# A change to a kernel

A Trainium2 kernel in raw Bass. Each change is traced through the code before it is run; then its result is given, and at the end why.

## The inputs

From the reference program:

~~~python
kernel_name = 'mk_flamingo_gated_d2_seqx_r8_b286d2'
~~~

The reference program's inputs, by name, type and shape:

~~~text
x: float32 [4, 256, 128]
ctx_512: float32 [4, 512, 64]
g_xattn: float32 [2]
g_ffn: float32 [2]
L0_xattn_Wk: float32 [128, 128]
L0_xattn_bk: float32 [128]
L0_xattn_Wq: float32 [128, 128]
L0_xattn_bq: float32 [128]
L0_xattn_Wv: float32 [128, 128]
L0_xattn_bv: float32 [128]
L0_xattn_Wck: float32 [64, 128]
L0_xattn_bck: float32 [128]
L0_xattn_Wcq: float32 [128, 128]
L0_xattn_bcq: float32 [128]
L0_xattn_Wcv: float32 [64, 128]
L0_xattn_bcv: float32 [128]
L0_xattn_Wp: float32 [128, 128]
L0_xattn_bp: float32 [128]
L0_ffn_gate_w: float32 [8, 128]
L0_ffn_wi_gate: float32 [8, 512, 128]
L0_ffn_wi_up: float32 [8, 512, 128]
L0_ffn_wo: float32 [8, 128, 512]
L1_xattn_Wq: float32 [128, 128]
L1_xattn_bq: float32 [128]
L1_xattn_Wk: float32 [64, 128]
L1_xattn_bk: float32 [128]
L1_xattn_Wv: float32 [64, 128]
L1_xattn_bv: float32 [128]
L1_ffn_Wg: float32 [8, 128]
L1_ffn_bg: float32 [8]
L1_ffn_w1: float32 [8, 256, 128]
L1_ffn_w2: float32 [8, 128, 128]
~~~

## The kernel

This version passes the check below. Parts that the changes do not touch are left out, as marked.

~~~python
from contextlib import ExitStack
import concourse.bass as bass
from concourse import mybir
F32 = mybir.dt.float32
BF16 = mybir.dt.bfloat16
U32 = mybir.dt.uint32
ALU = mybir.AluOpType
ACT = mybir.ActivationFunctionType
AX = mybir.AxisListType
P = 128
BANK = 512
EPS = 1e-5
CAPACITY_FACTOR = 1.25
NEG = -1.0e30
Q_PART = (0, 0, 0, 1, 1, 2)
K_PART = (0, 1, 2, 0, 1, 0)
B_Q, B_CQ, B_K = range(3)
def flamingo_gated_kernel(nc, a, out):
    B, S, D = a["x"].shape
    SC, DC = a["ctx_512"].shape[1:]
    H = 16
    HD = D // H
    SCALE = float(HD) ** -0.5
    NT = B * S // P
    QT = S // P
    NC = B * SC // P
    CT = SC // P
    TOK = B * S
    E = a["L0_ffn_gate_w"].shape[0]
    NF0 = a["L0_ffn_wi_gate"].shape[1] // P
    NF1 = a["L1_ffn_w1"].shape[1] // 2 // P
    CAPACITY = max(int(TOK / E * CAPACITY_FACTOR), 1)
    assert D == P and QT == 2 and CT == 4 and NF1 == 1 and NF0 == 4 and E == 8 and HD == 8
    PAIR, PAR = H // 2, 2
    ROWS = HD * len(Q_PART)
    ROWS_M = ROWS + 3
    QW = 2 * S
    KW = S + SC
    XW = QW + KW
    HA = HD + 1
    QUAD = 4
    NPT = 2 * 3 * QUAD
    RING = 3
    ctx = ExitStack()
    with ctx:
        def sb(name, shape, dt=F32):
            return ctx.enter_context(nc.sbuf_tensor(name, shape, dt))
        def sem(name):
            return ctx.enter_context(nc.semaphore(name))
# ... lines 50 to 53 left out
        w_v = sb("w_v", [P, D])
        w_p = sb("w_p", [P, D])
        w_ck = sb("w_ck", [DC + 1, D])
        w_cv = sb("w_cv", [DC + 1, D])
        w1_q = sb("w1_q", [P, D])
        w1_k = sb("w1_k", [DC + 1, D])
        w1_v = sb("w1_v", [DC + 1, D])
        w_perm = sb("w_perm", [P, 4, D])
        b_perm = sb("b_perm", [3, D])
        b_rows = sb("b_rows", [3, D])
        b1_row = sb("b1_row", [1, D])
        b_col = sb("b_col", [P, 3])
        b1_col = sb("b1_col", [P, 1])
        b_v = sb("b_v", [DC + 1, D])
        b_p = sb("b_p", [P, D])
        b_g = sb("b_g", [P, E])
        gates = sb("gates", [P, 4])
        tanh_g = sb("tanh_g", [P, 4])
        gw_rows = sb("gw_rows", [E, 2, D])
        gw_t = sb("gw_t", [P, 2, E])
        ident = sb("ident", [P, P])
# ... lines 75 to 85 left out
        h_t = sb("h_t", [P, TOK])
        c_t = sb("c_t", [DC + 1, NC * P])
        qk = sb("qk", [P, 2, XW])
        qk_r = sb("qk_r", [P, 2, XW])
        parts = sb("parts", [P, B, 3, XW], BF16)
        qcat = sb("qcat", [P, RING, PAR, PAIR, QW], BF16)
        kcat = sb("kcat", [P, RING, PAIR, KW], BF16)
        v_aug = sb("v_aug", [P, NT + NC, H, HA])
        N_P_PARTS = RING * 3 * XW // (2 * BANK)
        N_P_MORE = NPT - 2 * (2 * XW // BANK) - N_P_PARTS
        p_more = sb("p_more", [P, N_P_MORE * BANK])
        p_slots = [x.rearrange("p (s n) -> p s n", n=BANK)[:, i, :]
                   for x, m in ((qk[:, :, :].rearrange("p s n -> p (s n)"), 2 * XW // BANK),
                                (qk_r[:, :, :].rearrange("p s n -> p (s n)"), 2 * XW // BANK),
                                (parts[:, 0:RING].rearrange("p b c n -> p (b c n)")[:, 0:N_P_PARTS * 2 * BANK]
                                 .bitcast(F32), N_P_PARTS),
                                (p_more[:, :], N_P_MORE)) for i in range(m)]
# ... lines 103 to 106 left out
        nmax_t = sb("nmax_t", [2 * PAR * 3 * PAIR // 2, 2, S], BF16)
        o_sb = sb("o_sb", [P, 2, 2 * QT, QUAD, HA])
        o_rec = sb("o_rec", [P, 2, 2 * QT, QUAD])
        o_n = sb("o_n", [P, 2, 2 * QT, QUAD, HD])
        y_sb, y_t = h_sb, h_t
        x1_sb = sb("x1_sb", [P, NT, D])
        c_sb = x1_sb[:, :, :].rearrange("p t (u d) -> p (t u) d", d=DC)
        lg = sb("lg", [P, NT, E])
        top = sb("top", [P, NT, 8])
# ... lines 116 to 125 left out
        NRAW = 2
        def q_place(slot, first, n):
            return qcat[:, slot].rearrange("p a b n -> p (a b n)").bitcast(F32)[:, first:first + n]
        def k_place(slot, first, n):
            return kcat[:, slot].rearrange("p b n -> p (b n)").bitcast(F32)[:, first:first + n]
# ... lines 131 to 143 left out
        psum = ctx.enter_context(nc.psum_tensor("psum", [P, 8 * BANK], F32))
        def bank(i, n=1):
            return psum[:, i * BANK:(i + n) * BANK]
        in_x = sem("in_x")
        in_ctx = sem("in_ctx")
        in_w = sem("in_w")
        in_late = sem("in_late")
        consts = sem("consts")
        zero_in = [sem(f"zero_in{n}") for n in range(RING)]
        ones_in = [sem(f"ones_in{n}") for n in range(RING)]
        perm_in = sem("perm_in")
        tanh_in = sem("tanh_in")
        stats_in = [sem(f"stats_in{i}") for i in range(4)]
        rstd_in = [sem(f"rstd_in{i}") for i in range(4)]
        h_in = [sem(f"h_in{i}") for i in range(4)]
        job_done = sem("job_done")
        job_act = sem("job_act")
        job_dve = sem("job_dve")
        high_in = sem("high_in")
        rest_in = sem("rest_in")
        mid_in = sem("mid_in")
        parts_in = sem("parts_in")
        cat_in = [sem(f"cat_in{n}") for n in range(B)]
        cat_pool = sem("cat_pool")
        s1_full = sem("s1_full")
        s1_free = sem("s1_free")
        split_in = sem("split_in")
        mrow_in = [sem(f"mrow_in{n}") for n in range(2 * B)]
        s2_full = sem("s2_full")
        p_in = sem("p_in")
        masked = sem("masked")
        pv_done = sem("pv_done")
        ot_in = sem("ot_in")
        o_full = sem("o_full")
        o_clear = sem("o_clear")
        o_taken = sem("o_taken")
        rec_in = sem("rec_in")
        y_in = sem("y_in")
# ... lines 182 to 212 left out
        sc1_full = sem("sc1_full")
        nm1_in = sem("nm1_in")
        p1_in = sem("p1_in")
        p1t_full = sem("p1t_full")
        p1t_in = sem("p1t_in")
        o1_full = sem("o1_full")
        stored = sem("stored")
        dve_step = sem("dve_step")
        act_step = sem("act_step")
        pool_step = sem("pool_step")
        def linker(eng, s):
            count = [0]
            def link(ins):
                count[0] += 1
                ins.then_inc(s, 1)
                eng.wait_ge(s, count[0])
            return link
        jobs = [("ct", i, "act") for i in range(NC // 4)] + [("bias", 0, "act")]
        for b in range(B):
            jobs += [("xt", b // 2, "dve")] * (b % 2 == 0)
            jobs += [("q", b, "act"), ("k", b, "act"), ("ck", b, "act"), ("v", b, "act"), ("cv", b, "act")]
        def job_at(kind, index):
            return [j for j, (k, i, _) in enumerate(jobs) if (k, i) == (kind, index)][0]
        def taken_count(j):
            return sum(e == jobs[j][2] for _, _, e in jobs[:j + 1])
        def wait_taken(eng, j):
            eng.wait_ge(job_dve if jobs[j][2] == "dve" else job_act, taken_count(j))
        NPART = 2 * B
        PP = PAIR // 2
        def units_of(part):
            first = PP * (part % 2)
            u = [("cross", part, t, pair) for t in range(QT) for pair in range(first, first + PP)]
            u += [("late", part, 1, g) for g in range(first // 2, (first + PP) // 2)]
            return u + [("early", part, 0, first // 4)]
        TURN_LAG = 3
        N1 = len(units_of(0))
        pass1 = []
        for n in range(NPART):
            u = units_of(n)
            if n:
# ... lines 253 to 255 left out
        turn_at = {u[1]: i for i, u in enumerate(pass1) if u[0] == "turn"}
        split_after = {b: max(i for i, u in enumerate(pass1) if u[0] != "turn" and u[1] == b)
                       for b in range(NPART)}
        LEAD = N1 + 9
        def pass1_before(head):
            return min(len(pass1), LEAD + -(-head * (N1 + 1) // (H // 2)))
        NHEAD = B * H
        def q_cols(kind):
            return kind * S
        def k_cols(kind):
            return kind * S
        NHT = TOK // BANK
        TPH = BANK // P
        def expert_weights(layer, e):
            if layer == 0:
                return [a["L0_ffn_wi_gate"][e].rearrange("(n f) d -> f n d", f=P),
                        a["L0_ffn_wi_up"][e].rearrange("(n f) d -> f n d", f=P),
                        a["L0_ffn_wo"][e].rearrange("d (n f) -> d n f", f=P)]
            return [a["L1_ffn_w1"][e, 0:P, :].unsqueeze(1), a["L1_ffn_w1"][e, P:2 * P, :].unsqueeze(1),
                    a["L1_ffn_w2"][e].unsqueeze(1)]
        def nf_of(layer):
            return NF0 if layer == 0 else NF1
        def tr_jobs(layer):
            if layer == 0:
                return [[(m, n) for n in range(NF0)] for m in range(3)]
            return [[(m, 0) for m in range(3)]]
        block = ctx.enter_context(nc.Block())
        def experts_of(layer):
            nf = nf_of(layer)
            units = [(e, s, f) for e in range(E) for s in range(NHT) for f in range(nf)]
            lag = 2 if layer == 0 else 1
            down_after = {}
            trans_after = {}
            per = NHT * nf
            nj = len(tr_jobs(layer))
            for n in range(E * NHT):
                down_after.setdefault(min((n + 1) * nf - 1 + lag, len(units) - 1), []).append(n)
            for e in range(1, E):
                for j in range(nj):
                    at = (e - 1) * per + (3 + j if layer == 0 else 1)
                    trans_after.setdefault(at, []).append((e, j))
            return units, down_after, trans_after, nj
        O_BANK, OT_BANK = 6, 7
        TAKE_AT = 1
        N_CONSTS = 8
        COUNT_AFTER = 1
        KV1_BANK = [2, 3, 4, 5, 6, 7, 2, 3]
        N_IN_LATE = 11
        N_IN_W = 14
        ORDER = [experts_of(layer) for layer in range(2)]
        def lay_out(eng, b, groups, laid):
            for par, r in groups:
                half = slice(64 * par, 64 * par + 64)
                rows = slice(64 * par + HD * r, 64 * par + HD * (r + 1))
                eng.dma_start(qcat[rows, b % RING, par], parts[half, b, Q_PART[r], 0:QW]).then_inc(laid, 16)
                eng.dma_start(kcat[rows, b % RING], parts[half, b, K_PART[r], QW:XW]).then_inc(laid, 16)
            if b >= RING:
                for par in range(PAR):
                    other = slice(64 * (1 - par), 64 * (1 - par) + 3)
                    eng.dma_start(qcat[64 * par + ROWS:64 * par + ROWS_M, b % RING, par],
                                  qcat[other, b % RING, par]).then_inc(laid, 16)
        GROUPS = [(par, r) for par in range(PAR) for r in range(len(Q_PART))]
        SPLIT_DVE = 2
        N_POOL = 4
        def wait_laid(eng, b):
            if b == 0:
                eng.wait_ge(cat_pool, 32 * N_POOL)
            eng.wait_ge(cat_in[b], 32 * (len(GROUPS) - (N_POOL if b == 0 else 0)) + (16 * PAR if b >= RING else 0))
        @block.sync
        def _(sp):
            sp.dma_start(x_sb[:, :, :], a["x"].rearrange("b (t p) d -> p (b t) d", p=P)).then_inc(in_x, 16)
            sp.dma_start(c_sb[:, :, :], a["ctx_512"].rearrange("b (t p) d -> p (b t) d", p=P)).then_inc(in_ctx, 16)
            for b in range(RING):
                sp.wait_ge(parts_in, b + 1)
                sp.wait_ge(zero_in[b], 2)
                lay_out(sp, b, GROUPS[:len(GROUPS) - N_POOL] if b == 0 else GROUPS, cat_in[b])
            count = [0]
            def load(dst, src):
                sp.dma_start(dst, src).then_inc(in_late, 16)
                count[0] += 1
            load(w_p[:, :], a["L0_xattn_Wp"])
            load(b_p[:, :], a["L0_xattn_bp"].partition_broadcast(P))
            load(gw_rows[:, 0, :], a["L0_ffn_gate_w"])
            load(gw_rows[:, 1, :], a["L1_ffn_Wg"])
            load(b_g[:, :], a["L1_ffn_bg"].partition_broadcast(P))
            load(w1_q[:, :], a["L1_xattn_Wq"])
            load(b1_row[:, :], a["L1_xattn_bq"].unsqueeze(0))
            for w, n in ((w1_k, "k"), (w1_v, "v")):
                load(w[0:DC, :], a["L1_xattn_W" + n])
                load(w[DC:DC + 1, :], a["L1_xattn_b" + n].unsqueeze(0))
            assert count[0] == N_IN_LATE, count[0]
            for n in range(NPART):
                sp.wait_ge(s1_free, turn_at[n] + 1)
                for kind in range(2):
                    for par in range(PAR):
                        r = 3 * PP * (PAR * kind + par)
                        dst = qcat[64 * par + ROWS:64 * par + ROWS_M, n // 2 % RING, par]
                        sp.dma_start(dst[:, PP * (n % 2):PP * (n % 2 + 1), kind * S:kind * S + S],
                                     nmax_t[r:r + 3 * PP, n % 2, :]).then_inc(mrow_in[n], 16)
                if n == 2:
                    sp.wait_ge(s2_full, 3 * H)
                    sp.wait_ge(parts_in, B)
                    lay_out(sp, B - 1, GROUPS, cat_in[B - 1])
                if n == 4:
                    sp.wait_ge(s2_full, 3 * H * 2)
                    for e in range(NRAW):
                        for m, w in enumerate(expert_weights(0, e)):
                            sp.dma_start(raw[:, e, m, :, :], w).then_inc(raw_in[0][e], 16)
            for layer in range(2):
                nj = len(tr_jobs(layer))
                for e in range(NRAW if layer == 0 else 0, E):
                    if layer == 1 and e < NRAW:
                        sp.wait_ge(tr_full[0], len(tr_jobs(0)) * (E - NRAW + e + 1))
                    else:
                        sp.wait_ge(tr_full[layer], nj * (e - NRAW + 1))
                    for m, w in enumerate(expert_weights(layer, e)):
                        sp.dma_start(raw[:, e % NRAW, m, 0:nf_of(layer), :], w).then_inc(raw_in[layer][e % NRAW], 16)
            out_v = out.rearrange("b (t p) d -> p (b t) d", p=P)
            for s in range(NHT):
                sp.wait_ge(x4_in, s + 1)
                sp.dma_start(out_v[:, s * TPH:(s + 1) * TPH, :], x_sb[:, s * TPH:(s + 1) * TPH, :]).then_inc(stored, 16)
            sp.wait_ge(stored, 16 * NHT)
        @block.gpsimd
        def _(pool):
            link = linker(pool, pool_step)
            made = [0]
            def const(ins):
                made[0] += 1
                ins.then_inc(consts, 1)
                pool.wait_ge(consts, made[0])
# ... lines 386 to 389 left out
            const(pool.memset(half_neg[:, :], -0.5))
            const(pool.memset(c_t[DC:DC + 1, :], 1.0))
            const(pool.tensor_copy(ident_b[:, :], ident[:, :]))
            def lay_ones(slot):
                pool.wait_ge(zero_in[slot], 2)
                for par in range(PAR):
                    r = 64 * par + ROWS
                    pool.dma_start(kcat[r:r + 3, slot], ones_b[0:3 * PAIR, :]).then_inc(ones_in[slot], 16)
            pool.memset(kcat[:, 0], 0.0).then_inc(zero_in[0], 1)
            lay_ones(0)
            def rstd(i):
                pool.wait_ge(stats_in[i], NT)
                link(pool.tensor_scalar(ln_rstd[:, :], ln_mv[:, :, 1], EPS, None, ALU.add))
                pool.tensor_tensor(ln_rstd[:, :], ln_rstd[:, :], half_neg[:, :], ALU.pow).then_inc(rstd_in[i], 1)
            rstd(0)
            link(pool.memset(mask_b[:, :], 0.0))
            const(pool.affine_select(out=mask_b[:, :], in_=mask_b[:, :], pattern=[[-1, P]], compare_op=ALU.is_ge,
                                     fill=NEG, base=0, channel_multiplier=1))
            const(pool.affine_select(out=upto_b[:, :], in_=ones_b[:, 0:P], pattern=[[1, P]], compare_op=ALU.is_ge,
                                     fill=0.0, base=0, channel_multiplier=-1))
            const(pool.iota(iota_e[:, :], pattern=[[1, E]], base=0, channel_multiplier=0,
                            allow_small_or_imprecise_dtypes=True))
            const(pool.memset(v_aug[:, :, :, HD:HA], 1.0))
            pool.wait_ge(parts_in, 1)
            lay_out(pool, 0, GROUPS[len(GROUPS) - N_POOL:], cat_pool)
            pool.memset(qcat[:, 2], 0.0).then_inc(zero_in[2], 1)
            pool.memset(kcat[:, 2], 0.0).then_inc(zero_in[2], 1)
            for slot in range(1, RING):
                lay_ones(slot)
            for b in range(SPLIT_DVE, B):
                pool.wait_ge(high_in, b + 1)
                pool.wait_ge(rest_in, b)
                pool.wait_ge(parts_in, SPLIT_DVE)
                pool.tensor_tensor(qk_r[:, b % 2, :], qk[:, b % 2, :], parts[:, b, 0, :],
                                   ALU.subtract).then_inc(rest_in, 1)
            for b in range(SPLIT_DVE, B):
                pool.wait_ge(mid_in, b - SPLIT_DVE + 1)
                pool.tensor_tensor(parts[:, b, 2, :], qk_r[:, b % 2, :], parts[:, b, 1, :],
                                   ALU.subtract).then_inc(parts_in, 1)
            pool.wait_ge(in_late, 16 * N_IN_LATE)
            pool.wait_ge(tanh_in, 1)
            link(pool.tensor_scalar(bp_g[:, :], b_p[:, :], tanh_g[:, 0:1], None, ALU.mult))
            pool.tensor_tensor(x1_sb[:, :, :], x_sb[:, :, :], bp_g[:, :].unsqueeze(1).to_broadcast([P, NT, D]),
                               ALU.add).then_inc(xb_in, 1)
            def normalise(n):
                pool.wait_ge(rec_in, n + 1)
                link(pool.tensor_tensor(o_n[:, n % 2].rearrange("p k h d -> p (k h) d"),
                                        o_sb[:, n % 2].rearrange("p k h d -> p (k h) d")[:, :, 0:HD],
                                        o_rec[:, n % 2].rearrange("p k h -> p (k h)").unsqueeze(2)
                                        .to_broadcast([P, 2 * QT * QUAD, HD]), ALU.mult))
                b, at = n // (H // QUAD), n % (H // QUAD) * QUAD * HD
                pool.tensor_tensor(y_sb[:, QT * b:QT * (b + 1), at:at + QUAD * HD],
                                   o_n[:, n % 2, 0:QT].rearrange("p t h d -> p t (h d)"),
                                   o_n[:, n % 2, QT:2 * QT].rearrange("p t h d -> p t (h d)"),
                                   ALU.add).then_inc(y_in, 1)
            for head in range(NHEAD):
                pool.wait_ge(p_in, 3 * head + 1)
                diag = p_slots[(3 * head) % NPT].rearrange("p (c q) -> p c q", q=P)[:, 0:3:2, :]
                pool.affine_select(out=diag, in_=diag, pattern=[[0, 2], [1, P]], compare_op=ALU.is_ge, fill=0.0,
                                   base=0, channel_multiplier=-1).then_inc(masked, 1)
                if head % QUAD == QUAD - 1 and head >= 3 * QUAD:
                    normalise(head // QUAD - 3)
            normalise(NHEAD // QUAD - 3)
            normalise(NHEAD // QUAD - 2)
            normalise(NHEAD // QUAD - 1)
            for i in range(1, 4):
                rstd(i)
        @block.scalar
        def _(act):
            link = linker(act, act_step)
            count = [0]
            def load(dst, src):
                act.dma_start(dst, src).then_inc(in_w, 16)
                count[0] += 1
            load(w_ck[0:DC, :], a["L0_xattn_Wck"])
            load(w_ck[DC:DC + 1, :], a["L0_xattn_bck"].unsqueeze(0))
            load(w_cv[0:DC, :], a["L0_xattn_Wcv"])
            load(w_cv[DC:DC + 1, :], a["L0_xattn_bcv"].unsqueeze(0))
            load(w_q[:, :], a["L0_xattn_Wq"])
            load(w_cq[:, :], a["L0_xattn_Wcq"])
            load(w_k[:, :], a["L0_xattn_Wk"])
            for c, name in ((B_Q, "bq"), (B_CQ, "bcq"), (B_K, "bk")):
                load(b_rows[c:c + 1, :], a["L0_xattn_" + name].unsqueeze(0))
            load(w_v[:, :], a["L0_xattn_Wv"])
            load(b_v[DC:DC + 1, :], a["L0_xattn_bv"].unsqueeze(0))
            load(gates[:, 0:2], a["g_xattn"].partition_broadcast(P))
            load(gates[:, 2:4], a["g_ffn"].partition_broadcast(P))
            assert count[0] == N_IN_W, count[0]
            act.wait_ge(in_w, 16 * N_IN_W)
            act.activation(tanh_g[:, :], gates[:, :], ACT.Tanh).then_inc(tanh_in, 1)
            for j, (kind, i, engine) in enumerate(jobs):
                if engine != "act":
                    continue
                act.wait_ge(job_done, j + 1)
                if kind in ("q", "k", "ck") and i >= 2:
                    act.wait_ge(rest_in, i - 1)
                src, dst = bank(j % 8), qk[:, i % 2, :]
                if kind == "ct":
                    act.activation(c_t[0:DC, i * BANK:(i + 1) * BANK], src[0:DC, :], ACT.Copy).then_inc(job_act, 1)
                elif kind == "bias":
                    act.activation(b_col[:, :], src[:, 0:3], ACT.Copy).then_inc(job_act, 1)
                elif kind == "q":
                    act.wait_ge(job_act, taken_count(job_at("bias", 0)))
                    act.activation(dst[:, 0:S], src[:, 0:S], ACT.Identity, bias=b_col[:, B_Q:B_Q + 1])
                    act.activation(dst[:, S:QW], src[:, S:QW], ACT.Identity,
                                   bias=b_col[:, B_CQ:B_CQ + 1]).then_inc(job_act, 1)
                elif kind == "k":
                    act.activation(dst[:, QW:QW + S], src[:, 0:S], ACT.Identity,
                                   bias=b_col[:, B_K:B_K + 1]).then_inc(job_act, 1)
                elif kind == "v":
                    act.activation(v_aug[:, QT * i:QT * (i + 1), :, 0:HD],
                                   src[:, 0:QT * D].rearrange("p (t h d) -> p t h d", t=QT, h=H),
                                   ACT.Copy).then_inc(job_act, 1)
                elif kind == "cv":
                    act.activation(v_aug[:, NT + CT * i:NT + CT * (i + 1), :, 0:HD],
                                   src.rearrange("p (t h d) -> p t h d", t=CT, h=H), ACT.Copy).then_inc(job_act, 1)
                else:
                    act.activation(dst[:, QW + S:XW], src[:, :], ACT.Copy).then_inc(job_act, 1)
                    if i >= SPLIT_DVE:
                        act.wait_ge(job_act, taken_count(j))
                        act.activation(parts[:, i, 0, :], dst, ACT.Copy).then_inc(high_in, 1)
            for b in range(SPLIT_DVE, B):
                act.wait_ge(rest_in, b + 1)
                act.activation(parts[:, b, 1, :], qk_r[:, b % 2, :], ACT.Copy).then_inc(mid_in, 1)
            def take_values(n):
                act.wait_ge(pv_done, n + 1)
                if n >= 1:
                    act.wait_ge(o_full, n)
                act.activation(ot_sb[:, :], bank(O_BANK), ACT.Copy).then_inc(ot_in, 1)
            act.wait_ge(parts_in, B)
            for u in range(3 * NHEAD):
                head, w = u // 3, (S + P if u % 3 == 0 else BANK)
                if u == 2 * (2 * XW // BANK):
                    for n in range(RING):
                        wait_laid(act, n)
                act.wait_ge(s2_full, u + 1)
                if u >= NPT and u % (3 * QUAD) == 0:
                    act.wait_ge(pv_done, u // (3 * QUAD) - 1)
                act.activation(p_slots[u % NPT][:, 0:w], bank(4 + u % 2)[:, 0:w], ACT.Exp,
                               scale=SCALE).then_inc(p_in, 1)
                if u % (3 * QUAD) == TAKE_AT and u > 2 * 3 * QUAD:
                    take_values(u // (3 * QUAD) - 2)
            take_values(NHEAD // QUAD - 2)
            take_values(NHEAD // QUAD - 1)
            act.wait_ge(yt_full, 1)
            act.activation(y_t[:, 0:BANK], bank(0), ACT.Copy).then_inc(yt_act, 1)
            def take_ht(i):
                act.wait_ge(ht_full[i], 1)
                act.activation(h_t[:, 0:BANK], bank(0), ACT.Copy).then_inc(ht_act[i], 1)
            def experts(layer):
                units, _, trans_after, nj = ORDER[layer]
                take_ht(1 + 2 * layer)
                act.wait_ge(gap_in[layer], 1)
                act.activation(e_gap[:, :], gap[:, :], ACT.Exp).then_inc(e_gap_in[layer], 1)
                def take_weights(e, j):
                    k = nj * e + j
                    act.wait_ge(tr_full[layer], k + 1)
                    if e >= 2:
                        act.wait_ge(dn_full[layer], NHT * (e - 1))
                    w = tr_jobs(layer)[j]
                    if layer == 0:
                        dst = w_t[:, e % 2, w[0][0], :]
                        act.activation(dst, bank(k % 2), ACT.Copy).then_inc(wt_in[layer], 1)
                    else:
                        dst = w_t[:, e % 2, :, 0:P]
                        src = bank(k % 2)[:, 0:3 * P].rearrange("p (m f) -> p m f", m=3)
                        act.activation(dst, src, ACT.Copy).then_inc(wt_in[layer], 1)
                for j in range(nj):
                    take_weights(0, j)
# ... lines 559 to 566 left out
            for j in range(2 * B):
                act.wait_ge(kv1_full, j + 1)
                src = bank(KV1_BANK[j])
                if j < B:
                    act.activation(k1_t[:, j * BANK:(j + 1) * BANK], src, ACT.Copy).then_inc(kv1_act, 1)
                else:
                    dst = v1[:, CT * (j - B):CT * (j - B + 1), :]
                    act.activation(dst, src.rearrange("p (t d) -> p t d", t=CT), ACT.Copy).then_inc(kv1_act, 1)
            take_ht(2)
            for s in range(NHT):
# ... lines 577 to 587 left out
        def _(dve):
            link = linker(dve, dve_step)
            def permute_weights():
                dve.wait_ge(in_w, 16 * N_IN_W)
                for dst, src in ((w_perm[:, 0, :], w_q), (w_perm[:, 1, :], w_cq), (w_perm[:, 2, :], w_k),
                                 (w_perm[0:DC + 1, 3, :], w_ck), (b_perm[:, :], b_rows)):
                    dve.tensor_copy(dst.rearrange("k (par d pair) -> k par d pair", pair=PAIR, par=PAR),
                                    src[:, :].rearrange("k (pair par d) -> k par d pair", pair=PAIR, par=PAR))\
                       .then_inc(perm_in, 1)
# ... lines 597 to 610 left out
            def zero(slot):
                dve.memset(qcat[:, slot], 0.0).then_inc(zero_in[slot], 1)
                if slot:
                    dve.memset(kcat[:, slot], 0.0).then_inc(zero_in[slot], 1)
            zero(0)
            norm(0, x_sb, in_x, {0: 16})
            for j, (kind, i, engine) in enumerate(jobs):
                if kind == "xt":
                    dve.wait_ge(job_done, j + 1)
                    dve.tensor_copy(h_t[:, i * BANK:(i + 1) * BANK], bank(j % 8)).then_inc(job_dve, 1)
                elif kind == "cv" and i < SPLIT_DVE:
                    dve.wait_ge(job_act, taken_count(job_at("ck", i)))
                    dve.tensor_copy(parts[:, i, 0, :], qk[:, i, :]).then_inc(high_in, 1)
                    dve.wait_ge(high_in, i + 1)
                    dve.tensor_tensor(qk_r[:, i, :], qk[:, i, :], parts[:, i, 0, :],
                                      ALU.subtract).then_inc(rest_in, 1)
                    dve.wait_ge(rest_in, i + 1)
                    link(dve.tensor_copy(parts[:, i, 1, :], qk_r[:, i, :]))
                    dve.tensor_tensor(parts[:, i, 2, :], qk_r[:, i, :], parts[:, i, 1, :],
                                      ALU.subtract).then_inc(parts_in, 1)
            zero(1)
            def split_max(n):
                dve.wait_ge(s1_free, split_after[n] + 1)
                whole = nmax[:, n % 2].rearrange("p t k (r q) -> p t (k r) q", q=PP)
                part = [nmax_p[:, n % 2, :, :, i, :] for i in range(3)]
                link(dve.tensor_copy(part[0], whole))
                link(dve.tensor_tensor(nmax_r[:, :, :, :], whole, part[0], ALU.subtract))
                link(dve.tensor_copy(part[1], nmax_r[:, :, :, :]))
                dve.tensor_tensor(part[2], nmax_r[:, :, :, :], part[1], ALU.subtract).then_inc(split_in, 1)
            def take_sums(n):
                dve.wait_ge(o_full, n + 1)
                if n >= 2:
                    dve.wait_ge(y_in, n - 1)
                dve.tensor_copy(o_sb[:, n % 2], bank(OT_BANK).rearrange("p (k h c) -> p k h c", k=2 * QT, h=QUAD)
                                [:, :, :, 0:HA]).then_inc(o_taken, 1)
                dve.wait_ge(o_taken, n + 1)
                dve.reciprocal(o_rec[:, n % 2].rearrange("p k h -> p (k h)"),
                               o_sb[:, n % 2].rearrange("p k h d -> p (k h) d")[:, :, HD]).then_inc(rec_in, 1)
            dve.wait_ge(job_done, len(jobs))
            for j in range(len(jobs) - 8, len(jobs)):
                wait_taken(dve, j)
            dve.memset(bank(O_BANK), 0.0).then_inc(o_clear, 1)
            sums_after = {}
            for n in range(NHEAD // QUAD):
                at = min(pass1_before(QUAD * (n + 2) + 1) + 1, len(pass1) - 1)
                sums_after.setdefault(at, []).append(n)
            for i, u in enumerate(pass1):
# ... lines 658 to 687 left out
            def take_ht(i):
                dve.wait_ge(ht_full[i], 2)
                dve.tensor_copy(h_t[:, BANK:TOK], bank(1)).then_inc(ht_dve[i], 1)
            def choose(layer):
# ... lines 692 to 695 left out
                else:
                    link(dve.tensor_tensor(lg[:, :, :], src, b_g[:, :].unsqueeze(1).to_broadcast([P, NT, E]), ALU.add))
                for t in range(NT):
                    ins = dve.max(top[:, t, :], lg[:, t, :])
# ... lines 700 to 719 left out
            def combine(layer):
                if layer == 0:
                    dve.wait_ge(count_full, 1)
                    flat = "p k t e -> p (k t e)"
                    link(dve.tensor_scalar(fits[:, :, :, :].rearrange(flat), bank(7)[:, 0:2 * NT * E],
                                           float(CAPACITY) + 0.5, None, ALU.is_le))
                    link(dve.tensor_tensor(pick[:, :, :, :].rearrange(flat), pick[:, :, :, :].rearrange(flat),
                                           fits[:, :, :, :].rearrange(flat), ALU.mult))
                link(dve.tensor_tensor(comb[:, :, :], pick[:, 0, :, :], pick[:, 1, :, :], ALU.add))
            def experts(layer, x, x_out, x_out_in):
# ... lines 730 to 746 left out
                for i, (e, s, f) in enumerate(units):
                    n = NHT * e + s
                    dve.wait_ge(sg_in[layer], i + 1)
                    if f == 0 and n >= 2:
                        dve.wait_ge(dn_full[layer], n - 1)
                    dve.tensor_tensor(hh[:, n % 2, f, :], bank(3 + 2 * (i % 2)), sg[:, i % 2, :],
# ... lines 753 to 769 left out
            def max1(t):
                dve.wait_ge(sc1_full, t + 1)
                dve.tensor_reduce(s1_nmax[:, t:t + 1], bank(t % 2), AX.X, ALU.max, negate=True).then_inc(nm1_in, 1)
# ... lines 773 to 789 left out
        def _(pe):
            pe.wait_ge(consts, 4)
            for j, (kind, i, engine) in enumerate(jobs):
                if j >= 8:
                    wait_taken(pe, j - 8)
                dst = bank(j % 8)
                if kind == "xt":
                    for t in range(4 * i, 4 * i + 4):
                        pe.wait_ge(h_in[0], t + 1)
                        ins = pe.transpose(dst[:, (t % 4) * P:(t % 4 + 1) * P], h_sb[:, t, :], ident[:, :])
                elif kind == "ct":
                    pe.wait_ge(in_ctx, 16)
                    for t in range(4 * i, 4 * i + 4):
                        ins = pe.transpose(dst[0:DC, (t % 4) * P:(t % 4 + 1) * P], c_sb[:, t, :], ident[:, :])
                elif kind == "bias":
                    pe.wait_ge(in_w, 16 * N_IN_W)
                    pe.wait_ge(perm_in, 5)
                    ins = pe.transpose(dst[:, 0:3], b_perm[:, :], ident[0:3, 0:3])
                elif kind == "q":
                    if i % 2 == 0:
                        wait_taken(pe, job_at("xt", i // 2))
                    for c in range(2):
                        ins = pe.matmul(dst[:, c * S:(c + 1) * S], w_perm[:, c, :],
# ... lines 813 to 816 left out
                elif kind == "ck":
                    if i == 0:
                        for k in range(NC // 4):
                            wait_taken(pe, job_at("ct", k))
                    ins = pe.matmul(dst, w_perm[0:DC + 1, 3, :],
                                    c_t[:, i * SC:(i + 1) * SC], start=True, stop=True)
                elif kind == "v":
                    for t in range(QT):
                        tok = (QT * i + t) * P
                        pe.matmul(dst[:, t * P:(t + 1) * P], h_t[:, tok:tok + P], w_v[:, :],
                                  start=True, stop=False)
                        ins = pe.matmul(dst[:, t * P:(t + 1) * P], c_t[DC:DC + 1, 0:P], b_v[DC:DC + 1, :],
                                        start=False, stop=True)
                else:
# ... lines 831 to 834 left out
                ins.then_inc(job_done, 1)
            for j in range(len(jobs) - 8, len(jobs)):
                wait_taken(pe, j)
            def masked_scores(dst, q, k, width):
                pe.matmul(dst, q, k, start=True, stop=False, skip_group_check=True)
                return pe.matmul(dst[:, width - P:width], ident_b[:, :], mask_b[:, :], start=False, stop=True,
                                 skip_group_check=True)
            def pass1_unit(i):
# ... lines 843 to 855 left out
                b = part // 2
                if kind == "cross" and t == 0 and g == 0:
                    wait_laid(pe, b)
                    if b < RING:
                        pe.wait_ge(ones_in[b], 16 * PAR)
                for par in range(PAR):
                    q, k = qcat[:, b % RING, par], kcat[:, b % RING]
                    dst = bank(first + par)
                    if kind == "cross":
# ... lines 865 to 875 left out
            def scores2(head, part):
                b, h = head // H, head % H
                u = 3 * head + part
                if u >= 2:
                    pe.wait_ge(p_in, u - 1)
                if head % (H // 2) == 0 and part == 0:
                    pe.wait_ge(mrow_in[head // (H // 2)], 16 * 2 * PAR)
                dst, q, k = bank(4 + u % 2), qcat[:, b % RING, h % 2, h // 2, :], kcat[:, b % RING, h // 2, :]
                if part == 0:
                    pe.matmul(dst[:, 0:S], k[:, 0:P], q[:, 0:S], start=True, stop=True)
                    ins = pe.matmul(dst[:, S:S + P], k[:, P:S], q[:, P:S], start=True, stop=True)
                else:
                    for c in range(2):
                        key = S + (2 * (part - 1) + c) * P
                        ins = pe.matmul(dst[:, c * S:(c + 1) * S], k[:, key:key + P], q[:, S:QW],
                                        start=True, stop=True)
                ins.then_inc(s2_full, 1)
            def values(n, r):
                if r == 0:
                    if n >= 1:
                        pe.wait_ge(ot_in, n)
                    pe.wait_ge(masked, QUAD * (n + 1))
                if r == 2:
                    pe.wait_ge(p_in, 3 * QUAD * (n + 1))
                for j in range(QUAD):
                    head = QUAD * n + j
                    b, h = head // H, head % H
                    if r < 2:
                        p = p_slots[(3 * head) % NPT][:, (0 if r == 0 else S):(S if r == 0 else S + P)]
                        cols, v = slice(r * P, S), QT * b + r
                    else:
                        c = r - 2
                        p = p_slots[(3 * head + 1 + c // 2) % NPT][:, (c % 2) * S:(c % 2 + 1) * S]
                        cols, v = slice(S, 2 * S), NT + CT * b + c
                    ins = pe.matmul(bank(O_BANK)[32 * j:32 * j + HA, cols], v_aug[:, v, h, :], p,
                                    start=r in (0, 2), stop=r in (1, ROUNDS - 1), skip_group_check=True)
                if r == ROUNDS - 1:
                    ins.then_inc(pv_done, 1)
            def turn_values(n):
                pe.wait_ge(ot_in, n + 1)
                if n >= 1:
                    pe.wait_ge(o_taken, n)
                for k in range(2 * QT):
                    ins = pe.transpose(bank(OT_BANK)[:, k * P:(k + 1) * P], ot_sb[:, k * P:(k + 1) * P], ident[:, :])
                ins.then_inc(o_full, 1)
            ROUNDS = 2 + CT
            NG = NHEAD // QUAD
            pe.wait_ge(consts, N_CONSTS)
            pe.wait_ge(o_clear, 1)
            done = 0
            for u in range(3 * QUAD * (NG + 1)):
                n, k = u // (3 * QUAD), u % (3 * QUAD)
                if u % 3 == 0:
                    while done < pass1_before(u // 3):
                        pass1_unit(done)
                        done += 1
                if n < NG:
                    scores2(u // 3, u % 3)
                if n >= 2 and k == 3:
                    turn_values(n - 2)
                if n >= 1 and k % 2 == 1:
                    values(n - 1, k // 2)
            turn_values(NG - 1)
            pe.wait_ge(in_late, 16 * N_IN_LATE)
            pe.wait_ge(p_in, 3 * NHEAD)
            for layer in range(2):
                pe.transpose(bank(4)[:, layer * E:(layer + 1) * E], gw_rows[:, layer, :], ident[0:E, 0:E])
            pe.transpose(bank(4)[:, 2 * E:2 * E + 1], b1_row[:, :], ident[0:1, 0:1]).then_inc(gw_full, 1)
            pe.wait_ge(s1_free, len(pass1))
            for s in range(NHT):
                for t in range(TPH):
                    pe.wait_ge(y_in, H // QUAD * ((s * TPH + t) // QT + 1))
                    ins = pe.transpose(bank(s)[:, t * P:(t + 1) * P], y_sb[:, s * TPH + t, :], ident[:, :])
                ins.then_inc(yt_full, 1)
            for s in range(NHT):
                pe.wait_ge([yt_act, yt_dve][s], 1)
                for t in range(TPH):
                    tok = (s * TPH + t) * P
                    ins = pe.matmul(bank(2 + s)[:, t * P:(t + 1) * P], y_t[:, tok:tok + P], w_p[:, :],
                                    start=True, stop=True)
                ins.then_inc(proj_full, 1)
            def transpose_h(i):
                for s in range(NHT):
                    for t in range(TPH):
                        pe.wait_ge(h_in[i], s * TPH + t + 1)
                        ins = pe.transpose(bank(s)[:, t * P:(t + 1) * P], h_sb[:, s * TPH + t, :], ident[:, :])
                    ins.then_inc(ht_full[i], 1)
                pe.wait_ge(ht_act[i], 1)
                pe.wait_ge(ht_dve[i], 1)
            def experts(layer):
# ... lines 966 to 973 left out
                def transpose_weights(e, j):
                    k = nj * e + j
                    if j == 0:
                        pe.wait_ge(raw_in[layer][e % NRAW], 48 * (e // NRAW + 1))
                    if k >= 2:
                        pe.wait_ge(wt_in[layer], k - 1)
                    for c, (m, f) in enumerate(tr_jobs(layer)[j]):
                        ins = pe.transpose(bank(k % 2)[:, c * P:(c + 1) * P], raw[:, e % NRAW, m, f, :], ident[:, :])
                    ins.then_inc(tr_full[layer], 1)
                def go_down(n):
                    e, s = n // NHT, n % NHT
                    pe.wait_ge(wt_in[layer], nj * (e + 1))
                    pe.wait_ge(hh_in[layer], nf * (n + 1))
                    if n >= 2:
                        pe.wait_ge(dn_taken[layer], n - 1)
                    for t in range(TPH):
                        for f in range(nf):
                            ins = pe.matmul(bank(6 + n % 2)[:, t * P:(t + 1) * P], hh[:, n % 2, f, t * P:(t + 1) * P],
                                            w_t[:, e % 2, 2, f * P:(f + 1) * P], start=(f == 0), stop=(f == nf - 1))
                    ins.then_inc(dn_full[layer], 1)
                for j in range(nj):
                    transpose_weights(0, j)
                for i, (e, s, f) in enumerate(units):
                    if s == 0 and f == 0:
                        pe.wait_ge(wt_in[layer], nj * e + (2 if layer == 0 else 1))
                    if i >= 2:
# ... lines 1000 to 1003 left out
                    ins.then_inc(gu_full[layer], 1)
                    if i == COUNT_AFTER and layer == 0:
                        pe.wait_ge(pick_in, 1)
                        dst = bank(7)[:, 0:2 * NT * E].rearrange("p (k t e) -> p k t e", k=2, t=NT)
# ... lines 1008 to 1017 left out
            for j in range(2 * B):
# ... lines 1019 to 1025 left out
                if j < B:
                    ins = pe.matmul(dst, w1_k[:, :], c_t[:, j * SC:(j + 1) * SC], start=True, stop=True)
                else:
                    for c in range(CT):
                        tok = (CT * (j - B) + c) * P
                        ins = pe.matmul(dst[:, c * P:(c + 1) * P], c_t[:, tok:tok + P], w1_v[:, :],
                                        start=True, stop=True)
                ins.then_inc(kv1_full, 1)
            transpose_h(2)
            pe.wait_ge(kv1_act, 2 * B)
            for s in range(NHT):
                pe.matmul(bank(4 + s), w1_q[:, :], h_t[:, s * BANK:(s + 1) * BANK],
                          start=True, stop=True).then_inc(q1_full, 1)
            pe.wait_ge(q1_act, NHT)
            def scores1(t):
                if t >= 2:
                    pe.wait_ge(p1_in, t - 1)
                b = t // QT
                pe.matmul(bank(t % 2), q1_t[:, t * P:(t + 1) * P], k1_t[:, b * SC:(b + 1) * SC],
                          start=True, stop=True).then_inc(sc1_full, 1)
# ... lines 1046 to 1063 left out
_INS = ['x', 'ctx_512', 'g_xattn', 'g_ffn', 'L0_xattn_Wk', 'L0_xattn_bk', 'L0_xattn_Wq', 'L0_xattn_bq', 'L0_xattn_Wv',
        'L0_xattn_bv', 'L0_xattn_Wck', 'L0_xattn_bck', 'L0_xattn_Wcq', 'L0_xattn_bcq', 'L0_xattn_Wcv', 'L0_xattn_bcv',
        'L0_xattn_Wp', 'L0_xattn_bp', 'L0_ffn_gate_w', 'L0_ffn_wi_gate', 'L0_ffn_wi_up', 'L0_ffn_wo', 'L1_xattn_Wq',
        'L1_xattn_bq', 'L1_xattn_Wk', 'L1_xattn_bk', 'L1_xattn_Wv', 'L1_xattn_bv', 'L1_ffn_Wg', 'L1_ffn_bg',
        'L1_ffn_w1', 'L1_ffn_w2']
def kernel(**inputs):
# ... lines 1070 to 1075 left out
    for name in _INS:
        arr = _np.ascontiguousarray(inputs[name])
        arrays[f"in_{name}_dram"] = arr
        aps[name] = nc.dram_tensor(f"in_{name}_dram", arr.shape, _mybir.dt.from_np(arr.dtype),
                                   kind="ExternalInput").ap()
    out = nc.dram_tensor("out_0_dram", inputs["x"].shape, _mybir.dt.float32, kind="ExternalOutput").ap()
# ... lines 1082 to 1085 left out
~~~

## The check

Each version is built for the chip and then run in the instruction-level simulator with its race detector on. The run must end, and the outputs must be finite and agree with the reference within bounds. A version can fail by a data race, a semaphore race, a deadlock, NaN or inf, wrong values, a read of memory that it has not written, or a refusal by the build. The simulator fills memory that was never written with NaN and refuses most reads of bytes that still belong to an earlier tile.

## Change 1, to the kernel above

~~~diff
--- before.py
+++ after.py
@@ -228,9 +228,10 @@
                 eng.wait_ge(s, count[0])
             return link
         jobs = [("ct", i, "act") for i in range(NC // 4)] + [("bias", 0, "act")]
+        jobs += [("xt", 0, "dve")]
         for b in range(B):
-            jobs += [("xt", b // 2, "dve")] * (b % 2 == 0)
             jobs += [("q", b, "act"), ("k", b, "act"), ("ck", b, "act"), ("v", b, "act"), ("cv", b, "act")]
+            jobs += [("xt", 1, "dve")] * (b == 0)
         def job_at(kind, index):
             return [j for j, (k, i, _) in enumerate(jobs) if (k, i) == (kind, index)][0]
         def taken_count(j):
@@ -296,7 +297,7 @@
                     trans_after.setdefault(at, []).append((e, j))
             return units, down_after, trans_after, nj
         O_BANK, OT_BANK = 6, 7
-        TAKE_AT = 1
+        TAKE_AT = 0
         N_CONSTS = 8
         COUNT_AFTER = 1
         KV1_BANK = [2, 3, 4, 5, 6, 7, 2, 3]
@@ -325,7 +326,7 @@
         def _(sp):
             sp.dma_start(x_sb[:, :, :], a["x"].rearrange("b (t p) d -> p (b t) d", p=P)).then_inc(in_x, 16)
             sp.dma_start(c_sb[:, :, :], a["ctx_512"].rearrange("b (t p) d -> p (b t) d", p=P)).then_inc(in_ctx, 16)
-            for b in range(RING):
+            def lay_out_first(b):
                 sp.wait_ge(parts_in, b + 1)
                 sp.wait_ge(zero_in[b], 2)
                 lay_out(sp, b, GROUPS[:len(GROUPS) - N_POOL] if b == 0 else GROUPS, cat_in[b])
@@ -333,17 +334,20 @@
             def load(dst, src):
                 sp.dma_start(dst, src).then_inc(in_late, 16)
                 count[0] += 1
-            load(w_p[:, :], a["L0_xattn_Wp"])
-            load(b_p[:, :], a["L0_xattn_bp"].partition_broadcast(P))
-            load(gw_rows[:, 0, :], a["L0_ffn_gate_w"])
-            load(gw_rows[:, 1, :], a["L1_ffn_Wg"])
-            load(b_g[:, :], a["L1_ffn_bg"].partition_broadcast(P))
-            load(w1_q[:, :], a["L1_xattn_Wq"])
-            load(b1_row[:, :], a["L1_xattn_bq"].unsqueeze(0))
-            for w, n in ((w1_k, "k"), (w1_v, "v")):
-                load(w[0:DC, :], a["L1_xattn_W" + n])
-                load(w[DC:DC + 1, :], a["L1_xattn_b" + n].unsqueeze(0))
-            assert count[0] == N_IN_LATE, count[0]
+            def load_late():
+                load(w_p[:, :], a["L0_xattn_Wp"])
+                load(b_p[:, :], a["L0_xattn_bp"].partition_broadcast(P))
+                load(gw_rows[:, 0, :], a["L0_ffn_gate_w"])
+                load(gw_rows[:, 1, :], a["L1_ffn_Wg"])
+                load(b_g[:, :], a["L1_ffn_bg"].partition_broadcast(P))
+                load(w1_q[:, :], a["L1_xattn_Wq"])
+                load(b1_row[:, :], a["L1_xattn_bq"].unsqueeze(0))
+                for w, n in ((w1_k, "k"), (w1_v, "v")):
+                    load(w[0:DC, :], a["L1_xattn_W" + n])
+                    load(w[DC:DC + 1, :], a["L1_xattn_b" + n].unsqueeze(0))
+                assert count[0] == N_IN_LATE, count[0]
+            lay_out_first(0)
+            lay_out_first(1)
             for n in range(NPART):
                 sp.wait_ge(s1_free, turn_at[n] + 1)
                 for kind in range(2):
@@ -352,6 +356,9 @@
                         dst = qcat[64 * par + ROWS:64 * par + ROWS_M, n // 2 % RING, par]
                         sp.dma_start(dst[:, PP * (n % 2):PP * (n % 2 + 1), kind * S:kind * S + S],
                                      nmax_t[r:r + 3 * PP, n % 2, :]).then_inc(mrow_in[n], 16)
+                if n == 0:
+                    lay_out_first(2)
+                    load_late()
                 if n == 2:
                     sp.wait_ge(s2_full, 3 * H)
                     sp.wait_ge(parts_in, B)
@@ -919,6 +926,7 @@
                     ins = pe.transpose(bank(OT_BANK)[:, k * P:(k + 1) * P], ot_sb[:, k * P:(k + 1) * P], ident[:, :])
                 ins.then_inc(o_full, 1)
             ROUNDS = 2 + CT
+            ROUND_AT = (2, 4, 6, 8, 10, 11)
             NG = NHEAD // QUAD
             pe.wait_ge(consts, N_CONSTS)
             pe.wait_ge(o_clear, 1)
@@ -933,8 +941,8 @@
                     scores2(u // 3, u % 3)
                 if n >= 2 and k == 3:
                     turn_values(n - 2)
-                if n >= 1 and k % 2 == 1:
-                    values(n - 1, k // 2)
+                if n >= 1 and k in ROUND_AT:
+                    values(n - 1, ROUND_AT.index(k))
             turn_values(NG - 1)
             pe.wait_ge(in_late, 16 * N_IN_LATE)
             pe.wait_ge(p_in, 3 * NHEAD)
~~~

### Trace

1. The hunks, in order.
 - `jobs`: `("xt", 1, "dve")` moves from just before batch 2 to just after batch 0. This touches `h_t`, banks `j % 8`, `job_done`, `job_act` and `job_dve`.
 - `TAKE_AT` goes from 1 to 0. This touches `take_values`, bank 6, `ot_sb` and `ot_in`.
 - SP: the first layouts become `lay_out_first(b)`. Calls 0 and 1 stay in front. Call 2 and the 11 late loads move into the `NPART` loop at `n == 0`. This touches `cat_in[2]` and `in_late`.
 - PE: the new tuple `ROUND_AT = (2, 4, 6, 8, 10, 11)` replaces the odd values of `k` for `values`. This touches bank 6, `masked`, `p_in`, `ot_in` and `pv_done`.

2. Sizes. `S` = 256 and `SC` = 512. `ht` is taken as banks 0 and 1 with `h_t[:, BANK:TOK]`, so `TOK` = 1024, `B` = 4, `NT` = 8 and `NC` = 16. `NHEAD` = 64, `NG` = 16, `NPT` = 24 and `XW` = 1280.

3. Job order now: ct 0..3 are jobs 0..3, bias is 4, xt0 is 5, q0 k0 ck0 v0 cv0 are 6..10, xt1 is 11, batch 1 is 12..16, batch 2 is 17..21 and batch 3 is 22..26. That makes 27 jobs, as before. Could a reader of `h_t` come before its writer? q0 waits for `job_at("xt", 0)`, and batch 1 uses columns 256..511, which xt0 also wrote. q2 (job 17, `i % 2 == 0`) waits for `job_at("xt", 1)` = 11, which is `job_dve` ≥ 2. That ordering is closed by `wait_taken(pe, job_at("xt", i // 2))`.

4. Could the bank ring or DVE order lock up? Job 11 writes bank 3 after job 3 is taken (`job_act` ≥ 4). DVE handles job 5, then cv0's split (needs ck0 taken by ACT), then `job_done` ≥ 12. PE reaches job 11 through takes of jobs 0..3 and `h_in[0]`, whose producer `norm(0, ...)` precedes the job loop on DVE (its body is left out). Job 19 reuses bank 3 and waits for `job_dve` ≥ 2, and DVE gets there without job 19. No cycle appears. The xt1 copy writes columns 512..1023 while the matmuls of batches 0 and 1 read 0..511, so they are disjoint.

5. SP move. Does anything needed for `turn_at[0]` depend on batch 2's layout? `units_of(0)` has 8 + 2 + 1 = 11 units, so `LEAD` = 20. Part 0 reads batch 0 only, under `wait_laid(pe, b)`, while batch 2 is first needed at part 4. ACT waits for all three layouts at `u == 2 * (2 * XW // BANK)`, i.e. u = 10. SP needs `s1_free` to pass part 0's turn, and the printed lines ask only pass-1 work for that. The turn positions and part of `pass1_unit` are left out, but a turn that trails part 0 by `TURN_LAG` = 3 fits inside the 20 leading units. Batch 2 can then be laid out before ACT needs to pass u = 10.

6. Late loads. Pool waits for `in_late` ≥ 176 before its `xb_in` work and the masks. Pool's earlier work (zeroes, ones, its part of layout 0, the splits) is queued before that wait, so SP's path to `load_late()` does not need what comes after. PE waits for `in_late` only after the head loop. The destinations are their own buffers. No fault here.

7. `ROUND_AT`. For n = 1: r = 0 at k = 2, r = 1 at k = 4, r = 2 at k = 6, r = 3 at k = 8, r = 4 at k = 10, r = 5 at k = 11. All six rounds occur, in order. Round 0 of group 0 waits for `masked` ≥ 4, and head 3's mask needs `p_in` ≥ 10, which is u = 9. Round 2 waits for `p_in` ≥ 12. Exps u = 12..23 write slots 12..23 while group 0 reads slots 0..11, and u = 24 waits for `pv_done` ≥ 1. The placement alone holds.

8. `TAKE_AT`. The call stands under `if u % (3 * QUAD) == TAKE_AT and u > 2 * 3 * QUAD:`. Which u pass? With 1: u = 25, 37, ..., 181, giving `take_values(0)` to `take_values(13)`. With 0 the candidates are u = 0, 12, 24, 36, ..., 180. For u = 24 the second clause reads `24 > 24`, which is false. The first call is at u = 36, with n = 36 // 12 - 2 = 1. The last in the loop is u = 180, n = 13, followed by 14 and 15 after it. Is `take_values(0)` issued anywhere else? The two trailing calls are `NHEAD // QUAD - 2` = 14 and 15. It is never issued.

9. Follow `ot_in`. Its only printed increment is in `take_values`, so it stays 0 until ACT reaches u = 36.
 - PE in block n = 1 (u = 12..23) runs `values(0, 0..5)`. Round 0 has `n >= 1` false, so there is no `ot_in` wait. `pv_done` becomes 1 at u = 23.
 - PE at u = 24, 25, 26 issues `scores2` (`s2_full` can reach 27). At u = 26, k = 2 and n = 2, so `values(1, 0)` runs `pe.wait_ge(ot_in, 1)`.
 - ACT runs u = 24 (`pv_done` ≥ 1 is met), 25 and 26, then at u = 27 waits for `s2_full` ≥ 28.
 PE waits for `ot_in` ≥ 1, and ACT waits for an increment that only PE's later `scores2` gives. ACT cannot reach u = 36.

10. Could another engine free either wait? `s2_full` is raised only by PE, and `ot_in` only by ACT. Pool stops at the mask after head 8 (`p_in` ≥ 25) for lack of `p_in` ≥ 28. DVE in `take_sums(0)` waits for `o_full`, which `turn_values` would give at k = 3, after the stuck point. Nothing frees them.

11. Does a race come before this point? The rounds of group 0 write bank 6 after `o_clear`. ACT's first read of bank 6 after them never comes. Layout 2 goes to slot 2 after `zero_in[2]` ≥ 2 and `parts_in` ≥ 3. The p slots over `parts` start at u = 10, behind the laid waits of all three batches. None is found.

12. Weighing. The job order, the SP move and the round placement close on their waits. The skipped first `take_values` is independent of timing and leaves PE and ACT waiting on each other at about u = 26 and 27. The forecast is a deadlock.

Verdict before the run: it deadlocks (chance of passing: 2 in 100).

### Result

The version failed with a semaphore race.

~~~text
SemaphoreRace: Activation (I-609) increments semaphore 128:high_in from 2 to 3 and is not ordered after DVE (I-1512)'s wait for it >= 2, which can be met by DVE (I-1510) (incremented it to 2) and also by this update: on hardware the wait may pass after either.
~~~

## Trying a fix

The message sets Activation's increment of `high_in` from 2 to 3, the batch 2 copy into `parts[:, i, 0, :]`, against DVE's wait for 2 in batch 1's split. Before the change, `q2` needed `xt1`, which DVE took after batch 1's split; that closed the order. The moved `("xt", 1, "dve")` is taken between the splits of batches 0 and 1, and Activation's other wait there, `rest_in` >= `i - 1`, asks only for batch 0. So Activation's copy may run before DVE's second increment. The repair must order it after that increment: a wait for `high_in` >= `i` supplies this and keeps the early job. Behind this lies the deadlock of steps 8 and 9: with `TAKE_AT` 0, `u > 2 * 3 * QUAD` drops `take_values(0)`. The bound must admit u = 24.

~~~diff
--- before.py
+++ after.py
@@ -515,4 +515,5 @@
                     if i >= SPLIT_DVE:
                         act.wait_ge(job_act, taken_count(j))
+                        act.wait_ge(high_in, i)
                         act.activation(parts[:, i, 0, :], dst, ACT.Copy).then_inc(high_in, 1)
             for b in range(SPLIT_DVE, B):
@@ -535,5 +536,5 @@
                 act.activation(p_slots[u % NPT][:, 0:w], bank(4 + u % 2)[:, 0:w], ACT.Exp,
                                scale=SCALE).then_inc(p_in, 1)
-                if u % (3 * QUAD) == TAKE_AT and u > 2 * 3 * QUAD:
+                if u % (3 * QUAD) == TAKE_AT and u >= 2 * 3 * QUAD:
                     take_values(u // (3 * QUAD) - 2)
             take_values(NHEAD // QUAD - 2)
~~~

Activation's third increment now follows DVE's second, which is enough for DVE's wait. DVE reaches that second increment from ck1, already taken, so the new wait closes no cycle; for batch 3 it counts Activation's own increment. The bound gives `take_values` 0 to 13 at u = 24 to 180, then 14 and 15, each once. PE finishes group 0 at u = 23, so the take at 24 can pass. The remaining risk is the moved layout of batch 2 against left-out pass-1 lines. Chance of passing: 88 in 100.

The patched version passed the check.

The pass confirms both hunks together, neither alone, and not on a chip. The patch cures both faults and keeps the early xt1; the overlap it gives up is ACT's batch 2 copy running before DVE's batch 1 copy is done. "Activation's other wait there" is false as a singular: ACT also waits for `job_done` and `job_act`, though neither covers batch 1's split. "The repair must order it after that increment" is stricter than the rule: ordering it after DVE's wait, as before the change, would also do. "Activation's third increment" is the third increment of `high_in` and Activation's first.

## Why change 1 failed

An increment that a wait did not count is safe when it is ordered after the wait, or after the increments which the wait counted; it races when it is ordered after neither and the wait can also be met by it in place of a counted one. The settled semaphore rule says so. Before the change, `job_dve` reaching 2 put ACT's increment behind the wait itself. The patch uses the second arm.

For the second fault: a wait can be met only if the call that raises its semaphore is issued before the waiting engines block each other.

A chip could be harmed (not run): if ACT's increment came first, DVE's subtract could read `parts[:, 1, 0, :]` before its own copy had landed. The Trainium skill's VectorE page says the DRAIN does not make a same-engine read-after-write safe.

The trace in hindsight. Step 4 followed the xt1 move only for deadlock and for overlap in `h_t`, and step 3 only for readers of `h_t`. Neither asked what else `job_dve` >= 2 had been ordering. Step 11 then looked for earlier races in memory alone and wrote "None is found"; no step listed the writers of `high_in`. The two `.then_inc(high_in, 1)` lines, one on DVE and one on ACT, beside `dve.wait_ge(high_in, i + 1)`, showed it.

The conclusion of steps 8 to 10 holds on a recount. Step 10 misplaces DVE: by u = 26 PE has issued only `pass1_before(8)` = 32 pass-1 units, while `take_sums(0)` is placed at index `pass1_before(9) + 1` = 35, so DVE would be short of pass-1 work before it got there. That frees neither wait. The deadlock is a second real fault in the code, but the first run stopped before it, and the patched version mends it along with the race, so no run showed it. Step 12's statement that the job order closes on its waits is false, and its ranking missed the race, which lies in the earlier job phase.

To carry over. When a job that signals another engine is moved ahead of other work on its own engine, list every wait, and every increment which such a wait counts, that its signal used to keep ahead of the other engine's increments. Check above all the waits on semaphores that two engines increment, such as `high_in` here.
